# A change to a kernel

A Trainium2 kernel in raw Bass. Each change is traced through the code before it is run; then its result is given, and at the end why.

## The inputs

From the reference program:

~~~python
kernel_name = 'mk_decoder_preln_d2_seqx_r4_bd7a96'
~~~

The reference program's inputs, by name, type and shape:

~~~text
x: float32 [16, 256, 256]
ctx_1024: float32 [16, 77, 256]
mask_Bx1xSxS2_ff0: float32 [16, 1, 256, 77]
mask_SxS2_ik0: int32 [256, 77]
L0_attn_Wq: float32 [256, 256]
L0_attn_Wk: float32 [256, 256]
L0_attn_Wv: float32 [256, 256]
L0_attn_Wo: float32 [256, 256]
L0_attn_bo: float32 [256]
L0_xattn_wq: float32 [256, 16, 16]
L0_xattn_wk: float32 [256, 16, 16]
L0_xattn_wv: float32 [256, 16, 16]
L0_xattn_wo: float32 [16, 16, 256]
L0_ffn_gate_w: float32 [16, 256]
L0_ffn_w1: float32 [16, 256, 512]
L0_ffn_w2: float32 [16, 512, 256]
L1_attn_Wq: float32 [512, 256]
L1_attn_Wkv_down: float32 [64, 256]
L1_attn_Wk_up: float32 [512, 64]
L1_attn_Wv_up: float32 [512, 64]
L1_attn_Wo: float32 [256, 512]
L1_xattn_Wq: float32 [256, 256]
L1_xattn_bq: float32 [256]
L1_xattn_Wk: float32 [256, 256]
L1_xattn_bk: float32 [256]
L1_xattn_Wv: float32 [256, 256]
L1_xattn_bv: float32 [256]
L1_xattn_Wo: float32 [256, 256]
L1_xattn_bo: float32 [256]
L1_ffn_w_gate: float32 [768, 256]
L1_ffn_w_up: float32 [768, 256]
L1_ffn_w_down: float32 [256, 768]
~~~

## The kernel

This version passes the check below. Parts that the changes do not touch are left out, as marked.

~~~python
import numpy as np
import concourse.bass as bass
from concourse import mybir
from collections import namedtuple
from contextlib import ExitStack
F32 = mybir.dt.float32
BF16 = mybir.dt.bfloat16
I32 = mybir.dt.int32
U32 = mybir.dt.uint32
I16 = mybir.dt.int16
U16 = mybir.dt.uint16
ALU = mybir.AluOpType
ACT = mybir.ActivationFunctionType
AX = mybir.AxisListType
RMAX = bass.bass_isa.ReduceOp.max
B, S, D = 16, 256, 256
S2 = 77
H, HD = 16, 16
T = 512
NT = T // 128
NB = T // S
NG = B * S // T
E, TOPK = 16, 2
CAP = int(1.25 * B * S * TOPK / E)
SLOTS = E * CAP
FF0 = 512
H1, HD1 = 8, 64
LR = 64
FF1 = 768
FC = FF1 // 128
BLK = 32
LN_EPS = 1e-5
DEN_EPS = 1e-5
QMAX = 32767.0
WMAX = 7.0
def signals(nc, ctx, names):
    return namedtuple("Signals", names)(*[ctx.enter_context(nc.semaphore(name)) for name in names.split()])
def clear(nc, q):
    numbers = sorted(s.num for s in q)
    while numbers:
        run = 1
        while run < len(numbers) and numbers[run] == numbers[0] + run:
# ... lines 43 to 49 stand in the diff
    return ap.unsqueeze(axis).broadcast_to(shape)
class Norm:
    def __init__(self, nc, ctx, tag):
        sb = lambda name, shape: ctx.enter_context(nc.sbuf_tensor(f"{tag}_{name}", shape, F32))
        self.stats = sb("stats", [128, NT, 6])
        self.mv = sb("mean_var", [128, NT, 2])
        self.ve = sb("var_eps", [128, NT])
        self.rstd = sb("rstd", [128, NT])
        self.power = sb("power", [128, NT])
        self.h = sb("h", [128, NT, D])
    def vector(self, v, q, src, n, tiles=range(NT), before=None):
        self.moments(v, q, src, n, tiles, before)
        self.scale(v, q, src, n, tiles)
    def moments(self, v, q, src, n, tiles=range(NT), before=None):
        before = NT * n if before is None else before
        for j in tiles:
            v.bn_stats(self.stats[:, j, :], src[:, j, :]).then_inc(q.ln_stats, 1)
        v.wait_ge(q.ln_stats, before + len(tiles))
        for j in tiles:
            v.bn_aggr(self.mv[:, j, :], self.stats[:, j, :]).then_inc(q.ln_moments, 1)
        v.wait_ge(q.ln_moments, before + len(tiles))
        own = slice(tiles[0], tiles[-1] + 1)
        v.tensor_scalar(self.ve[:, own], self.mv[:, own, 1], LN_EPS, None, ALU.add).then_inc(q.ln_var, 1)
    def scale(self, v, q, src, n, tiles=range(NT)):
        v.wait_ge(q.ln_rstd, n + 1)
        for j in tiles:
            v.tensor_scalar(self.h[:, j, :], src[:, j, :], self.mv[:, j, 0:1], self.rstd[:, j:j + 1],
                            ALU.subtract, ALU.mult).then_inc(q.ln_h, 1)
    def gpsimd(self, g, q, n, tiles=range(NT)):
        own = slice(tiles[0], tiles[-1] + 1)
        g.wait_ge(q.ln_var, n + 1)
        g.tensor_tensor(self.rstd[:, own], self.ve[:, own], self.power[:, own], ALU.pow).then_inc(q.ln_rstd, 1)
    def tensor(self, p, q, n, banks, ident, before=None):
        before = NT * n if before is None else before
        for j in range(NT):
            p.wait_ge(q.ln_h, before + j + 1)
            for c in range(2):
                t = p.transpose(banks[c][:, 128 * j:128 * j + 128], self.h[:, j, 128 * c:128 * c + 128], ident)
        t.then_inc(q.hT_psum, 1)
    def scalar(self, a, q, n, banks, hT):
        a.wait_ge(q.hT_psum, n + 1)
        for c in range(2):
            a.activation(hT[:, c, :], banks[c][:, :], ACT.Copy).then_inc(q.hT_ready, 1)
def fill_selector(g, q, out, conditions):
# ... lines 94 to 103 left out
NEARLY = 6
# ... lines 105 to 128 left out
def layer0(nc, ctx, c, io, dr):
    st = ExitStack()
    with st:
        def sb(name, shape, dt=F32):
            return st.enter_context(nc.sbuf_tensor("a_" + name, shape, dt))
# ... lines 134 to 147 left out
        before = sb("before", [128, 128], BF16)
# ... lines 149 to 177 left out
        at = c.wgT[:, :, :].rearrange("p c n -> p (c n)")[:, 0:NT * D].rearrange("p (j n) -> p j n", j=NT)
# ... lines 179 to 194 left out
        ctx_x = [c.expert_x[:, 308 * k:308 * k + 308].rearrange("p (u b k) -> p u b k", u=2, b=NB) for k in range(NEARLY)]
# ... lines 196 to 216 left out
        q = signals(nc, st, "a_w a_pool a_dve xin_in xr_in ctx_in mask_in x2_stored stored zeroed "
# ... lines 218 to 220 left out
                            "made0 made1 made2 made3 kept0 kept1 kept2 kept3 l_in l_made l_kept l_out_kept")
# ... lines 222 to 227 left out
        y_rows = dr["x_a"].rearrange("(i j p) n -> i p j n", p=128, j=NT)
        ctx_cols = io["ctxT"].rearrange("(i b) (c p) k -> i c p b k", b=NB, p=128)
        mask_rows = io["mask_Bx1xSxS2_ff0"].rearrange("(i j p) k -> i p j k", p=128, j=NT)
        slot_rows = dr["slots_in"].rearrange("(a p r) n -> a p (r n)", p=128, r=4)
# ... lines 232 to 249 left out
            g, s = group_step(t)
            if s % 2 == 0 and there(g):
                front["lin", g, s // 2] = len(front)
            if s % 2 and there(g - 2):
                front["x", g - 2, s // 2] = len(front)
            for name, ahead in UNITS[s]:
                if there(g + ahead):
                    k = turn_of % 4
                    place[name, g + ahead] = (k, used[k])
                    used[k] += 1
                    turn_of += 1
        def bank(name, i):
            return P[4 + place[name, i][0]]
        def room(e, name, i):
            k, n = place[name, i]
            if n:
                e.wait_ge(kept[k], n)
        def full(name, i):
            return made[place[name, i][0]]
        def wait_full(e, name, i):
            k, n = place[name, i]
            e.wait_ge(made[k], n + 1)
        def freed(name, i):
            return kept[place[name, i][0]]
        def wait_kept(e, name, i):
            k, n = place[name, i]
            e.wait_ge(kept[k], n + 1)
        def position(h):
            return 4 * (h % 8 // 2) + 2 * (h // 8) + h % 2
        LATER = {79: "xk0", 80: "xv0 xk1", 82: "xv1", 83: "xm0", 84: "vo0", 85: "xm1 vo1", 86: "xk2 xv2", 87: "xk3",
                 91: "xv3", 92: "xm2", 93: "vo2", 95: "xm3 vo3 xk4 xv4 xk5 xv5 xm4 vo4 xm5 vo5"}
        later_units = [n for t in sorted(LATER) for n in LATER[t].split()]
        assert len(later_units) == 4 * NEARLY
        def later_at(t):
            return [(n[:2], int(n[2:])) for n in LATER.get(t, "").split()]
        def later_bank(name, j):
            return P[later_units.index(f"{name}{j}") % 4]
        def wait_later_kept(e, name, j):
            kind = [n for n in later_units if (n[:2] == "vo") == (name == "vo")]
            e.wait_ge(q.l_out_kept if name == "vo" else q.l_kept, kind.index(f"{name}{j}") + 1)
        def wait_later_made(e, name, j):
            e.wait_ge(q.l_made, later_units.index(f"{name}{j}") + 1)
        weights = ((wk, io["L0_attn_Wk"]), (wq, io["L0_attn_Wq"]), (wv, io["L0_attn_Wv"]),
                   (wo, io["L0_attn_Wo"]), (xwq, io["L0_xattn_wq"]), (xwk, io["L0_xattn_wk"]),
# ... lines 294 to 300 stand in the diff
                    s.dma_start(xin[:, :, :], x_rows[i]).then_inc(q.xin_in, 16)
                def fetch_residual(i):
                    s.dma_start(xr[:, :, :], x_rows[i]).then_inc(q.xr_in, 16)
                def fetch_context(i):
                    for u in range(2):
                        s.dma_start(ctxT[:, u, :, :], ctx_cols[i, u]).then_inc(q.ctx_in, 16)
                def fetch_mask(i):
                    s.dma_start(amask[i % 2][:, :, :], mask_rows[i]).then_inc(q.mask_in, 16)
                fetch(0)
                for dst, src in weights:
                    s.dma_start(dst[:, :, :], src.rearrange("(c p) n -> p c n", p=128)).then_inc(q.a_w, 16)
                s.dma_start(bo[:, :], io["L0_attn_bo"].unsqueeze(0).broadcast_to([128, D])).then_inc(q.a_w, 16)
                fetch_residual(0)
                fetch_context(0)
                fetch_mask(0)
                fetch_mask(1)
                for t in range(FIRST, LAST):
                    g, k = group_step(t)
                    if k == 1 and 1 <= g < 3:
                        if g == 1:
                            s.wait_ge(q.a_pool, NPOOL)
                        for a in range(NZ // 2 * (g - 1), NZ // 2 * g):
                            s.dma_start(slot_rows[a], zeros).then_inc(q.zeroed, 16)
                    if k == 5 and there(g + 3):
                        s.wait_ge(h_s[0], NT * (g + 3))
                        fetch(g + 3)
                    if k == 3 and g >= 1 and there(g):
                        wait_kept(s, "proj1", g - 1)
                        fetch_residual(g)
                    if k == 4 and g >= 1 and there(g):
                        wait_full(s, "xv", g - 1)
                        fetch_context(g)
                    if k == 0 and g >= 3 and there(g - 1):
                        s.wait_ge(q.front_kept, 4 * front["x", g - 3, NT - 1] + 4)
                        fetch_mask(g - 1)
                    if k == 6 and there(g - 3):
                        wait_kept(s, "xproj0", g - 3)
                        wait_kept(s, "xproj1", g - 3)
                        s.dma_start(y_rows[g - 3], x2[:, :, :]).then_inc(q.x2_stored, 16)
                    if k == 1 and g == NG:
                        wait_full(s, "val3", NG - 1)
                        for n, w in ctx_w.items():
                            s.dma_start(w, io["L1_xattn_" + n].rearrange("(c p) n -> p c n", p=128)).then_inc(q.l_in, 16)
                        s.dma_start(ctx_bo, io["L1_xattn_bo"].unsqueeze(0).broadcast_to([128, D])).then_inc(q.l_in, 16)
                        for n in ("bq", "bk", "bv"):
                            for u in range(2):
                                s.dma_start(c.second[n][:, u:u + 1], io["L1_xattn_" + n][128 * u:128 * u + 128].unsqueeze(1)).then_inc(q.l_in, 16)
                        for j in range(NEARLY):
                            for u in range(2):
                                s.dma_start(ctx_x[j][:, u, :, :], ctx_cols[j, u]).then_inc(q.l_in, 16)
                        for e in range(3):
                            load_expert(s, c, io, e)
                    if k == 0 and there(g - 5):
                        s.wait_ge(q.slots_ready, g - 4)
                        s.dma_start(dr["slot_g"][g - 5], slot_g[:, :, :].rearrange("p k j -> p (k j)")).then_inc(q.stored, 16)
                        s.dma_start(dr["wt"][g - 5], wt[:, :, :].rearrange("p k j -> p (k j)")).then_inc(q.stored, 16)
# ... lines 357 to 365 stand in the diff
            @block.gpsimd
            def _(g_):
                p = g_
                p.memset(minus[:, :], -0.5).then_inc(q.a_pool, 1)
                k = [q.a_pool, 1]
                fill_selector(p, k, headsel[:, :], [(0, 1, [[-16, 8]], ALU.is_ge), (15, -1, [[16, 8]], ALU.is_ge)])
                fill_selector(p, k, causal[:, :], [(0, -1, [[1, 128]], ALU.is_ge)])
                fill_selector(p, k, before[:, :], [(0, -1, [[1, 128]], ALU.is_gt)])
                p.iota(eid[:, :], [[1, E]], base=0, channel_multiplier=0, allow_small_or_imprecise_dtypes=True).then_inc(q.a_pool, 1)
                p.memset(eps[:, :], 0.0).then_inc(q.a_pool, 1)
                n = k[1] + 2
                for hh in range(4):
                    p.wait_ge(q.a_pool, n + hh)
                    p.affine_select(out=eps[:, :], in_=eps[:, :], pattern=[[0, 1]], base=-(32 * hh + HD), channel_multiplier=1,
                                    compare_op=ALU.not_equal, fill=DEN_EPS).then_inc(q.a_pool, 1)
                def clear_rooms():
                    for k in range(2):
                        p.memset(xvpad[k][:, :, :, :], 0.0).then_inc(q.a_pool, 1)
                        p.memset(state[k][:, :, :, :, :], 0.0).then_inc(q.a_pool, 1)
                    p.memset(vpad[1][:, :, :, :], 0.0).then_inc(q.a_pool, 1)
                    p.wait_ge(q.a_pool, NPOOL - 4)
                    for k in range(2):
                        p.memset(xvpad[k][:, :, :, HD:HD + 1], 1.0).then_inc(q.a_pool, 1)
                    p.memset(vpad[1][:, :, :, HD:HD + 1], 1.0).then_inc(q.a_pool, 1)
                    p.memset(h2[1][:, :, :], 0.0).then_inc(q.a_pool, 1)
                assert n + 13 == NPOOL
                def deviation(n, i):
                    p.wait_ge(var_s[n], i + 1)
                    p.tensor_tensor(rstd[n][:, :], ve[n][:, :], minus[:, :], ALU.pow).then_inc(rstd_s[n], 1)
                def one_of_two(i):
                    wait_kept(p, "k0", i)
                    wait_kept(p, "k1", i)
                    if i == 0:
                        p.wait_ge(q.a_dve, NDVE)
                    if i >= 2:
                        wait_full(p, "val3", i - 2)
                    for m in range(2):
                        for e in range(2):
                            p.tensor_scalar(pkm[i % 2][e][:, m, :], pk[:, m, :], parity[:, e:e + 1], 1.0, ALU.mult, ALU.mult).then_inc(q.km_ready, 1)
                def less_maximum(i, j):
                    n = NT * i + j
                    p.wait_ge(q.Lm_ready, n + 1)
                    p.tensor_tensor(L[n % 2][:, :, :], L[n % 2][:, :, :], bcast(Lm[n % 2][:, :], 2, S2), ALU.subtract).then_inc(q.sub_ready, 1)
# ... lines 409 to 414 left out
                def scatter(i, k):
# ... lines 416 to 419 left out
                    for j in range(NT):
                        p.indirect_dma_start(out=dr["slots_in"], out_offset=bass.IndirectOffsetOnAxis(ap=slot_s[:, k, j:j + 1], axis=0),
# ... lines 422 to 448 left out
            @block.tensor
            def _(p):
# ... lines 451 to 609 left out
                def context_unit(name, j):
                    n = later_units.index(f"{name}{j}")
                    B_ = later_bank(name, j)
                    if n == 0:
                        p.wait_ge(q.l_in, 16 * (11 + 2 * NEARLY))
# ... lines 615 to 627 left out
                    x.then_inc(q.l_made, 1)
# ... lines 629 to 757 left out
            @block.scalar
# ... lines 759 to 911 left out
            @block.vector
            def _(v):
# ... lines 914 to 1021 left out
                def weigh(i):
# ... lines 1023 to 1036 left out
                    if i:
                        v.wait_ge(q.stored, 32 * i)
# ... lines 1039 to 1121 left out
def share(nc, ctx, c):
    room = ctx.enter_context(nc.sbuf_tensor("shared", [128, 10240], F32))
    c.expert_w = [room[:, 2048 * k:2048 * k + 2048] for k in range(3)]
    c.expert_x = room[:, 6144:10240]
    c.arrived = signals(nc, ctx, "ew0 ew1 ew2 ex0 ex1 ex2 first0 first1 first2 first3 first4")
    c.first = (c.arrived.first0, c.arrived.first1, c.arrived.first2, c.arrived.first3, c.arrived.first4)
    def part(at, shape, dt=F32):
# ... lines 1129 to 1142 left out
    pre["slot"] = [ctx.enter_context(nc.sbuf_tensor(f"slot_{k}", [128, TOPK * NT], I32)) for k in range(2)]
    pre["wt"] = [ctx.enter_context(nc.sbuf_tensor(f"wt_{k}", [128, TOPK * NT], F32)) for k in range(2)]
    for n in ("bq", "bk", "bv"):
        pre[n] = ctx.enter_context(nc.sbuf_tensor("second_" + n, [128, 2], F32))
# ... lines 1147 to 1153 left out
    c.second_signals = signals(nc, ctx, "c_w slot0_in slot1_in x0_in x1_in c_ctx_in")
# ... lines 1155 to 1162 left out
def load_slots(s, c, dr, e):
    rows = dr["slots_in"].rearrange("(e j p) d -> e p j d", p=128, j=CAP // 128)[e]
    s.dma_start(slots_of(c, e % 3), rows).then_inc((c.arrived.ex0, c.arrived.ex1, c.arrived.ex2)[e % 3], 16)
def load_first_slots(s, c, dr):
    rows = dr["slots_in"].rearrange("(e j p) d -> e p j d", p=128, j=CAP // 128)[0]
# ... lines 1168 to 1179 left out
        s.dma_start(pre["wdn"][:, :, LR * k:LR * k + LR], io["L1_attn_Wkv_down"].rearrange("(c p) n -> p c n", p=128)).then_inc(done, 16)
    for n, name in (("xwqT", "Wq"), ("xwk", "Wk"), ("xwv", "Wv"), ("xwo", "Wo")):
        s.dma_start(pre[n], io["L1_xattn_" + name].rearrange("(c p) n -> p c n", p=128)).then_inc(done, 16)
    s.dma_start(pre["bo"], io["L1_xattn_bo"].unsqueeze(0).broadcast_to([128, D])).then_inc(done, 16)
    s.dma_start(pre["imask"], io["mask_SxS2_ik0"].rearrange("(j p) k -> p j k", p=128)).then_inc(done, 16)
def fetch_second(s, c, dr, i):
    pre, sq, k = c.second, c.second_signals, i % 2
    r_in, x_in = (sq.slot0_in, sq.slot1_in)[k], (sq.x0_in, sq.x1_in)[k]
    s.dma_start(pre["slot"][k][:, :], dr["slot_g"][i]).then_inc(r_in, 16)
    s.dma_start(pre["wt"][k][:, :], dr["wt"][i]).then_inc(x_in, 16)
    s.dma_start(pre["xin"][k], dr["x_a"].rearrange("(i j p) n -> i p j n", p=128, j=NT)[i]).then_inc(x_in, 16)
def fetch_second_context(s, c, io):
    cols = io["ctxT"].rearrange("(i b) (c p) k -> i p c b k", b=NB, p=128)
    for i in range(NEARLY, NG):
        for u in range(2):
            s.dma_start(c.second["ctxT"][i - NEARLY][:, u, :, :], cols[i][:, u]).then_inc(c.second_signals.c_ctx_in, 16)
def experts(nc, ctx, c, io, dr):
    st = ExitStack()
    with st:
        def sb(name, shape, dt=F32):
            return st.enter_context(nc.sbuf_tensor("b_" + name, shape, dt))
        P = c.banks
        ident = c.ident[:, :]
        RT = CAP // 128
        HC = CAP // 2
        HN = 2 * FF0 // 128
        w1 = [c.expert_w[k][:, 0:1024].rearrange("p (c f) -> p c f", c=2) for k in range(3)]
        w2 = [c.expert_w[k][:, 1024:2048].rearrange("p (c d) -> p c d", c=4) for k in range(3)]
        X = [slots_of(c, k) for k in range(3)]
        XT = [sb(f"XT_{k}", [128, 2, CAP]) for k in range(2)]
        G = [sb(f"G_{k}", [128, 4, CAP]) for k in range(2)]
        Y = [sb(f"Y_{k}", [128, RT, D]) for k in range(2)]
        W = [sb(f"w_rows_{k}", [128, FF1 * D // 128 // BLK, BLK]) for k in range(3)]
        Wi = sb("w_int", [128, FF1 * D // 128 // BLK, BLK], I16)
        wa = sb("w_amax", [128, FF1 * D // 128 // BLK])
        wi = sb("w_inv", [128, FF1 * D // 128 // BLK])
        WT = [w[:, :, :].rearrange("p c n -> p (c n)") for w in (c.wuT, c.wgT, c.wdT)]
        out_rows = dr["slots_out"].rearrange("(e j p) d -> e p j d", p=128, j=RT)
        q = signals(nc, st, "xT_psum xT_ready g_psum g_ready y_psum y_ready b_out0 b_out1 w_in w_steps wt_psum wt_ready")
        w_there = (c.arrived.ew0, c.arrived.ew1, c.arrived.ew2)
        x_there = (c.arrived.ex0, c.arrived.ex1, c.arrived.ex2)
        left = (q.b_out0, q.b_out1)
        NTURN = 2 * FC // 4
# ... lines 1223 to 1228 stand in the diff
                for e in range(E):
                    if e + 3 < E:
                        s.wait_ge(q.xT_psum, RT * (e + 1))
                        load_slots(s, c, dr, e + 3)
                    if e < E - 1:
                        s.wait_ge(q.y_ready, RT * (e + 1))
                        s.dma_start(out_rows[e], Y[e % 2][:, :, :]).then_inc(left[e % 2], 16)
                    if e + 3 < E:
                        load_expert(s, c, io, e + 3)
                    if e == E - 3:
                        load_second_projections(s, c, io)
                    if e == E - 2:
                        s.wait_ge(q.xT_psum, RT * E)
                        fetch_second(s, c, dr, 0)
                        load_second_weights(s, c, io)
                        fetch_second(s, c, dr, 1)
                        fetch_second_context(s, c, io)
                for j in range(RT):
                    s.wait_ge(q.y_ready, RT * (E - 1) + j + 1)
                    s.dma_start(out_rows[E - 1][:, j, :], Y[(E - 1) % 2][:, j, :]).then_inc(left[(E - 1) % 2], 16)
                s.wait_ge(left[0], 16 * (E // 2))
                s.wait_ge(left[1], 16 * (E // 2 - 1 + RT))
            @block.tensor
            def _(p):
                def by_width(e, j):
                    n = RT * e + j
                    k = e % 3
                    if e == 0:
                        p.wait_ge(c.first[j], 16)
                    elif j == 0:
                        p.wait_ge(x_there[k], 16 * (e // 3 + (0 if k == 0 else 1)))
                    if n >= 2:
                        p.wait_ge(q.xT_ready, n - 1)
                    for u in range(2):
                        t = p.transpose(P[n % 2][:, 128 * u:128 * u + 128], X[k][:, j, 128 * u:128 * u + 128], ident)
                    t.then_inc(q.xT_psum, 1)
                def hidden(e, n):
                    m, f = n // 4, n % 4
                    if n == 0:
                        p.wait_ge(w_there[e % 3], 32 * (e // 3 + 1))
                    if f == 0:
                        p.wait_ge(q.xT_ready, RT * e + (3 if m == 0 else RT))
                    if HN * e + n >= 2:
# ... lines 1272 to 1311 left out
            @block.scalar
# ... lines 1313 to 1322 left out
            @block.vector
# ... lines 1324 to 1367 left out
def layer1(nc, ctx, c, io, dr):
    st = ExitStack()
    with st:
        def sb(name, shape, dt=F32):
            return st.enter_context(nc.sbuf_tensor("c_" + name, shape, dt))
        P = c.banks
        ident = c.ident[:, :]
        HW = H1 * HD1
        NP = H1 // 2
        NS = NB * NP
        KX = NB * S2
        pre = c.second
        aT, wqn, won, wkn, wvn, wdn = pre["aT"], pre["wqn"], pre["won"], pre["wkn"], pre["wvn"], pre["wdn"]
        wa = sb("wa", [128, 2, NP, 2, LR])
        wb = sb("wb", [128, NP, D])
        xwqT, xwk, xwv, xwo = (pre[n] for n in ("xwqT", "xwk", "xwv", "xwo"))
        bq, bk, bv = pre["bq"], pre["bk"], pre["bv"]
        bo, imask = pre["bo"], pre["imask"]
        keep = sb("keep", [128, NB, S2])
        pen = sb("pen", [128, NB, S2])
        minus = sb("minus", [128, NT])
        slot, wt, xin = pre["slot"], pre["wt"], pre["xin"]
        rows = [c.expert_w[0].rearrange("p (k j d) -> p k j d", k=TOPK, j=NT), sb("rows_1", [128, TOPK, NT, D])]
        x3 = [sb(f"x3_{k}", [128, NT, D]) for k in range(3)]
        x4 = [sb(f"x4_{k}", [128, NT, D]) for k in range(2)]
        x5 = sb("x5", [128, NT, D])
        h = [sb(f"h_{n}", [128, NT, D]) for n in range(3)]
        stats = [sb(f"stats_{n}", [128, NT, 6]) for n in range(3)]
        mv = [sb(f"mean_var_{n}", [128, NT, 2]) for n in range(3)]
        ve = [sb(f"var_eps_{n}", [128, NT]) for n in range(3)]
        rstd = [sb(f"rstd_{n}", [128, NT]) for n in range(3)]
        shift = [sb(f"shift_{n}", [128, NT]) for n in range(3)]
        hT0 = sb("hT0", [128, 2, T])
        hT = sb("hT", [128, 2, T])
        latT = [sb(f"latT_{k}", [128, T]) for k in range(2)]
        lat = [sb(f"lat_{k}", [128, NT, LR]) for k in range(2)]
        qT = [sb(f"qT_{k}", [128, NP, T]) for k in range(2)]
        nmax = [sb(f"nmax_{k}", [128, 2, 2]) for k in range(2)]
        sums = [sb(f"sums_{k}", [128, 2, 2]) for k in range(2)]
        rsum = [sb(f"rsum_{k}", [128, 2, 2]) for k in range(2)]
        pr = [sb(f"pr_{k}", [128, 2, 2, S]) for k in range(2)]
        PT = [sb(f"PT_{k}", [128, 2, 2, S]) for k in range(2)]
        ctxT = pre["ctxT"]
        later = c.later
        xm, vo = later.xm, later.vo
        kbT = [sb(f"kbT_{k}", [128, 2, NB, S2]) for k in range(NG - NEARLY)]
        vbT = [sb(f"vbT_{k}", [128, 2, NB, S2]) for k in range(NG - NEARLY)]
        pen2 = sb("pen2", [128, NB, NB, S2])
        L = sb("L", [128, NT, S2])
        xmax = sb("xmax", [128, NT])
        xsum = sb("xsum", [128, NT])
        xr = sb("xr", [128, NT])
        xPT = sb("xPT", [S2, T])
        amax = sb("amax", [128, 1])
        q = signals(nc, st, "c_pool c_dve rows0 rows1 stored "
                            "absorb_psum absorb_kept mixed st0 st1 st2 mo0 mo1 mo2 ve0 ve1 ve2 rs0 rs1 rs2 h0 h1 h2 sh0 sh1 sh2 "
                            "s_psum nmax_ready exp_ready rsum_ready pr_ready pt_psum PTa_ready PTd_ready a_psum aT_ready "
                            "l_made l_kept l_out_kept kept_dve L_kept L_ready xmax_ready xe_ready xr_ready  amax_part amax_ready "
                            "made0 made1 made2 kept0 kept1 kept2")
        sq = c.second_signals
        r_in, x_in, rows_in = (sq.slot0_in, sq.slot1_in), (sq.x0_in, sq.x1_in), (q.rows0, q.rows1)
        stat_s, mom_s, var_s, rstd_s, h_s = ((q.st0, q.st1, q.st2), (q.mo0, q.mo1, q.mo2), (q.ve0, q.ve1, q.ve2),
                                             (q.rs0, q.rs1, q.rs2), (q.h0, q.h1, q.h2))
        shift_s = (q.sh0, q.sh1, q.sh2)
        made, kept = (q.made0, q.made1, q.made2), (q.kept0, q.kept1, q.kept2)
        x5_rows = dr["x_c"].rearrange("(i j p) n -> i p j n", p=128, j=NT)
        FIRST = -3 * NS + 6
        def group_step(t):
            return t // NS, t % NS
        def there(i):
            return 0 <= i < NG
        UNITS = {0: (("xturn", -2, 1), ("q3", 0, 1), ("xout0", -2, 2), ("xout1", -2, 2)),
                 1: (("turn0a", 1, 1), ("turn0b", 1, 1)),
                 2: (("project1", -1, 1),),
                 3: (("lat", 1, 1),),
                 4: (("turn2a", -2, 1), ("turn2b", -2, 1), ("latk", 1, 1), ("q0", 1, 1)),
                 5: (("q1", 1, 1), ("turn1a", -1, 1), ("turn1b", -1, 1)),
                 6: (("q2", 1, 1), ("xs", -1, 1)),
                 7: (("project0", 0, 1),)}
        Z = NG - 1
        TAIL = NS * Z + NS - 1
        TAIL_UNITS = (("project0", Z, 1), ("xturn", Z - 1, 1), ("xout0", Z - 1, 2), ("project1", Z, 1), ("norm1_0", Z, 1), ("xout1", Z - 1, 2),
                      ("xs_0", Z, 1), ("norm1_1", Z, 1), ("xturn_0", Z, 1), ("xs_1", Z, 1), ("xout0", Z, 2), ("xturn_1", Z, 1), ("xout1", Z, 2),
                      ("turn2a", Z - 1, 1), ("turn2b", Z - 1, 1), ("norm2_0", Z, 1), ("norm2_1", Z, 1))
        place, used, filled = {}, [0, 0, 0], [0, 0, 0]
        turn_of = 0
        def give(name, i, n):
            k = turn_of % 3
            place[name, i] = (k, used[k], filled[k])
            used[k] += 1
            filled[k] += n
        for t in range(FIRST, TAIL):
            g, s = group_step(t)
            for name, ahead, n in UNITS[s]:
                if there(g + ahead):
                    give(name, g + ahead, n)
                    turn_of += 1
        for name, i, n in TAIL_UNITS:
            give(name, i, n)
            turn_of += 1
        after = {name: n for units in UNITS.values() for name, _, n in units}
        after.update({name: n for name, _, n in TAIL_UNITS})
        def rows_of(part):
            return range(NT) if part is None else range(2 * part, 2 * part + 2)
        def slice_of(part):
            return slice(0, NT) if part is None else slice(2 * part, 2 * part + 2)
        def turn_no(i, part):
            return i + 1 + (part or 0)
        def rows_done(i, part):
            return NT * i + (NT if part is None else 2 * part + 2)
        def bank(name, i):
            return P[5 + place[name, i][0]]
        def room(e, name, i):
            k, _, n = place[name, i]
            if n:
                e.wait_ge(kept[k], n)
        def full(name, i):
            return made[place[name, i][0]]
        def wait_full(e, name, i):
            k, n, _ = place[name, i]
            e.wait_ge(made[k], n + 1)
        def freed(name, i):
            return kept[place[name, i][0]]
        def wait_kept(e, name, i, parts=None):
# ... lines 1492 to 1498 stand in the diff
                    if g - 2 == Z:
                        for b in range(NB):
                            wait_kept(s, f"xout{b}", Z)
                            s.dma_start(x5_rows[Z][:, 2 * b:2 * b + 2, :], x4[Z % 2][:, 2 * b:2 * b + 2, :]).then_inc(q.stored, 16)
                    elif there(g - 2):
                        wait_kept(s, "xout0", g - 2)
                        wait_kept(s, "xout1", g - 2)
                        s.dma_start(x5_rows[g - 2], x5[:, :, :]).then_inc(q.stored, 16)
                    if there(g + 4):
                        s.wait_ge(q.mixed, 2 * NT * (g + 3))
                        fetch_second(s, c, dr, g + 4)
                s.wait_ge(q.stored, 16 * (NG + NB - 1))
            @block.gpsimd
            def _(p):
                p.memset(minus[:, :], -0.5).then_inc(q.c_pool, 1)
                p.wait_ge(q.c_pool, 1)
                def gather(i, m):
                    k = i % 2
                    if m == 0:
                        p.wait_ge(r_in[k], 16 * (i // 2 + 1))
                        if i >= 2:
                            p.wait_ge(q.mixed, 2 * NT * (i - 1))
                    p.indirect_dma_start(out=rows[k][:, m // NT, m % NT, :], out_offset=None, in_=dr["slots_out"],
                                         in_offset=bass.IndirectOffsetOnAxis(ap=slot[k][:, m:m + 1], axis=0),
                                         bounds_check=SLOTS - 1, oob_is_err=False).then_inc(rows_in[k], 16)
                def deviation(n, i, part=None):
                    own = slice_of(part)
                    p.wait_ge(var_s[n], turn_no(i, part))
                    p.tensor_tensor(rstd[n][:, own], ve[n][:, own], minus[:, own], ALU.pow).then_inc(rstd_s[n], 1)
                for t in range(FIRST, TAIL + 1):
                    g, s = group_step(t)
                    if s == 0 and there(g + 1):
                        deviation(0, g + 1)
                    if s == 3 and there(g - 2):
                        deviation(2, g - 2)
                    if s == 4 and there(g - 1):
                        deviation(1, g - 1)
                    if there(g):
                        k = t % 2
                        p.wait_ge(q.rsum_ready, t + 1)
                        for e in range(2):
                            for u in range(2):
                                p.tensor_scalar(pr[k][:, e, u, :], pr[k][:, e, u, :], rsum[k][:, e, u:u + 1], 1.0,
# ... lines 1542 to 1553 left out
            @block.tensor
            def _(p):
                p.wait_ge(sq.c_w, 16 * NLOAD)
# ... lines 1557 to 1570 left out
                p.wait_ge(sq.c_ctx_in, 32 * (NG - NEARLY))
                for k in range(NG - NEARLY):
                    context_columns(p, P[2 * k], xwk, ctxT[k]).then_inc(q.l_made, 1)
                    context_columns(p, P[2 * k + 1], xwv, ctxT[k]).then_inc(q.l_made, 1)
                for k in range(NG - NEARLY):
                    p.wait_ge(q.l_kept, 2 * k + 2)
                    context_scores(p, P[2 * k], xwqT, bq, kbT[k]).then_inc(q.l_made, 1)
                    context_outputs(p, P[2 * k + 1], xwo, vbT[k]).then_inc(q.l_made, 1)
                def scores(t):
                    g, s = group_step(t)
                    b, m = s // NP, s % NP
                    if t == 0:
                        p.wait_ge(q.l_kept, 3 * (NG - NEARLY))
                        p.wait_ge(q.l_out_kept, NG - NEARLY)
# ... lines 1585 to 1764 left out
            @block.scalar
            def _(a):
# ... lines 1767 to 1776 left out
                for k in range(NG - NEARLY):
                    a.wait_ge(q.l_made, 2 * k + 1)
                    keep_context(a, kbT[k], P[2 * k], bk).then_inc(q.l_kept, 1)
                    a.wait_ge(q.l_made, 2 * k + 2)
                    keep_context(a, vbT[k], P[2 * k + 1], bv).then_inc(q.l_kept, 1)
                for k in range(NG - NEARLY):
                    a.wait_ge(q.l_made, 2 * (NG - NEARLY) + 2 * k + 1)
                    a.activation(later.scores_row[NEARLY + k], P[2 * k][:, 0:3 * KX], ACT.Copy).then_inc(q.l_kept, 1)
# ... lines 1785 to 1882 left out
            @block.vector
            def _(v):
                v.memset(c.amax[:, :], 0.0).then_inc(q.c_dve, 1)
                v.wait_ge(sq.c_w, 16 * NLOAD)
                v.tensor_scalar(keep[:, :, :], imask[:, :, :], 0.0, HD ** -0.5, ALU.not_equal, ALU.mult).then_inc(q.c_dve, 1)
                v.wait_ge(q.c_dve, 2)
                v.tensor_scalar(pen[:, :, :], keep[:, :, :], HD ** -0.5, 1e9 * HD ** 0.5, ALU.subtract, ALU.mult).then_inc(q.c_dve, 1)
                def late_context():
                    for k in range(NG - NEARLY):
                        v.wait_ge(q.l_made, 2 * (NG - NEARLY) + 2 * k + 2)
                        v.tensor_tensor(vo[NEARLY + k], P[2 * k + 1][0:S2, :].rearrange("p (b n) -> p b n", b=NB), bcast(bo[0:S2, :], 1, NB),
# ... lines 1894 to 1907 left out
                def mix(i, k):
                    if k == 0:
                        v.wait_ge(x_in[i % 2], 32 * (i // 2 + 1))
                        v.wait_ge(rows_in[i % 2], 16 * TOPK * NT * (i // 2 + 1))
# ... lines 1912 to 1944 left out
                def penalties(i):
                    if i == 0:
                        v.wait_ge(q.c_dve, 3)
                    if i == NEARLY:
                        v.wait_ge(q.l_kept, 3 * (NG - NEARLY))
# ... lines 1950 to 1984 left out
                def add_context(i, parts=(0, 1)):
                    if 0 in parts:
# ... lines 1987 to 1989 left out
                        if i:
                            v.wait_ge(q.stored, 16 * i)
# ... lines 1992 to 2090 left out
        clear(nc, sq)
def feed_forward(nc, ctx, c, io, dr, out):
    st = ExitStack()
    with st:
        def sb(name, shape, dt=F32):
            return st.enter_context(nc.sbuf_tensor("d_" + name, shape, dt))
# ... lines 2097 to 2100 left out
        W = 2 * T
# ... lines 2102 to 2118 left out
        sq = [spare[:, W:W + T].bitcast(U16), sb("sig_int", [128, W], U16)[:, :]]
# ... lines 2120 to 2122 left out
        u_room = [sig.bitcast(I16)[:, W * k:W * k + W] for k in range(2)] + [sq[1].bitcast(I16)]
# ... lines 2124 to 2158 left out
        x_rows = dr["x_c"].rearrange("(i j p) n -> i p j n", p=128, j=NT)
        out_rows = out.rearrange("(i j p) n -> i p j n", p=128, j=NT)
        q = signals(nc, st, "max_made max_turned peak_made peak_spread scale_steps scaled xi_ready xq_ready unit_made unit_kept bank_free "
# ... lines 2162 to 2165 left out
        with nc.Block() as block:
            @block.sync
# ... lines 2168 to 2181 left out
            @block.gpsimd
            def _(p):
                for n in range(NTILE):
# ... lines 2185 to 2187 left out
                    p.tensor_scalar(sq[n % 2], sig, 65536.0, 1.0, ALU.mult, ALU.mult).then_inc(q.sq_ready, 1)
            @block.tensor
# ... lines 2190 to 2236 left out
            @block.scalar
# ... lines 2238 to 2300 left out
            @block.vector
            def _(v):
# ... lines 2303 to 2342 left out
                def activate(n):
                    v.wait_ge(q.gi_ready, n + 1)
                    v.wait_ge(q.sq_ready, n + 1)
                    v.tensor_tensor(tile(n), pair(sq[n % 2]), pair(gi[n % 3]), ALU.mult).then_inc(q.act_ready, 1)
# ... lines 2347 to 2407 left out
                    product(n)
                    if r == 0:
                        make_unit("o", (scale["a"][:, :], scale["u"][:, :]))
                    product_magnitude(n)
                    if r + 2 < NTILE and IN_TURN[r + 2] in A_ON_DVE:
                        a_integers(IN_TURN[r + 2])
                v.wait_ge(q.prod_part, len(PRODUCT_KEPT))
                v.wait_ge(q.prod_ready, NTILE)
                largest("o")
                find_peak("o")
                make_scale("o")
                def scale_piece(j):
                    v.wait_ge(q.oi_ready, j + 1)
                    v.tensor_scalar(raw[:, :, 128 * j:128 * j + 128], pieces(o_room[j]), scale["o"][:, :], None, ALU.mult).then_inc(q.of_ready, 1)
                def scale_tile(n):
                    room = pair(o_room[(n + 1) % NO])
                    if n in IN_BANKS:
                        v.wait_ge(q.oi_ready, NT + IN_BANKS.index(n) + 1)
                    else:
                        k = later.index(n)
                        v.wait_ge(q.ui_again, k + 1)
                        v.wait_ge(q.ai_again, k + 1)
                        v.wait_ge(q.of_ready, n + 1 - FT)
                        v.scalar_tensor_tensor(room, pair(a_room[k % NI]), inv["o"][:, :], pair(u_room[k % NI]), ALU.mult, ALU.mult).then_inc(q.o_again, 1)
                        v.wait_ge(q.o_again, k + 1)
                    v.tensor_scalar(tile(n), room, scale["o"][:, :], None, ALU.mult).then_inc(q.of_ready, 1)
                for j in range(NT):
                    scale_piece(j)
                for n in range(FT, 2 * FT):
                    scale_tile(n)
                for g in range(NG):
                    v.wait_ge(arrived[g], 16)
                    for j in range(NT):
                        n = NT * g + j
                        v.wait_ge(q.y_psum, n + 1)
                        v.tensor_tensor(xin[g][:, j, :], P[n % 8][:, 0:D], xin[g][:, j, :], ALU.add).then_inc(q.y_ready, 1)
                        if j < FT and g + 2 < NG:
                            scale_tile(FT * (g + 2) + j)
        clear(nc, q)
class Common:
    pass
def program(nc, io, dr, out):
    ctx = ExitStack()
    with ctx:
        c = Common()
        c.banks = [ctx.enter_context(nc.psum_tensor(f"bank{k}", [128, 512], F32)) for k in range(8)]
        c.scattered = ctx.enter_context(nc.semaphore("scattered"))
        c.gathered = ctx.enter_context(nc.semaphore("gathered"))
        c.ident = ctx.enter_context(nc.sbuf_tensor("ident", [128, 128], F32))
        with ExitStack() as once:
            q = signals(nc, once, "ident_made")
            with nc.Block() as block:
                @block.gpsimd
                def _(g):
                    g.memset(c.ident[:, :], 0.0).then_inc(q.ident_made, 1)
                    g.wait_ge(q.ident_made, 1)
                    g.affine_select(out=c.ident[:, :], in_=c.ident[:, :], pattern=[[-1, 128]], base=0, channel_multiplier=1,
                                    compare_op=ALU.not_equal, fill=1.0).then_inc(q.ident_made, 1)
            clear(nc, q)
        c.wuT = ctx.enter_context(nc.sbuf_tensor("wuT", [128, 2, FF1], F32))
        c.wgT = ctx.enter_context(nc.sbuf_tensor("wgT", [128, 2, FF1], F32))
        c.wdT = ctx.enter_context(nc.sbuf_tensor("wdT", [128, FC, D], F32))
        c.hT_all = ctx.enter_context(nc.sbuf_tensor("hT_all", [128, 2, B * S], F32))
        c.amax = ctx.enter_context(nc.sbuf_tensor("amax_all", [128, 1], F32))
        with ExitStack() as layers:
            share(nc, layers, c)
            layer0(nc, ctx, c, io, dr)
            experts(nc, ctx, c, io, dr)
            layer1(nc, ctx, c, io, dr)
        feed_forward(nc, ctx, c, io, dr, out)
def kernel(**inputs):
    import numpy as _np
    import concourse.bacc as _bacc
    from concourse import mybir as _mybir
    from concourse.bass_utils import run_bass_kernel_spmd as _run
    t = {k: _np.asarray(v) for k, v in inputs.items()}
    lay = {k: v for k, v in t.items()}
    lay["x"] = t["x"].reshape(B * S, D)
    lay["ctxT"] = t["ctx_1024"].transpose(0, 2, 1)
    lay["mask_Bx1xSxS2_ff0"] = t["mask_Bx1xSxS2_ff0"].reshape(B * S, S2)
    del lay["ctx_1024"]
    for k in ("L0_attn_Wq", "L0_attn_Wk", "L0_attn_Wv", "L0_attn_Wo", "L0_ffn_gate_w",
              "L1_attn_Wkv_down", "L1_attn_Wo", "L1_xattn_Wq"):
        lay[k] = t[k].T
    for k in ("wq", "wk", "wv"):
        lay["L0_xattn_" + k] = t["L0_xattn_" + k].reshape(D, D)
    lay["L0_xattn_wo"] = t["L0_xattn_wo"].reshape(D, D)
    nc = _bacc.Bacc("TRN2", target_bir_lowering=False, num_devices=1)
    arrays, io = {}, {}
    for k, v in lay.items():
        arrays[k] = _np.ascontiguousarray(v)
        io[k] = nc.dram_tensor(k, v.shape, _mybir.dt.from_np(v.dtype), kind="ExternalInput").ap()
    f32, i32 = _mybir.dt.float32, _mybir.dt.int32
    dr = {}
    for k, shape, dt in (("x_a", (B * S, D), f32), ("x_c", (B * S, D), f32), ("slots_in", (SLOTS, D), f32),
                         ("slots_out", (SLOTS, D), f32), ("slot_g", (NG, 128, TOPK * NT), i32),
                         ("wt", (NG, 128, TOPK * NT), f32)):
        dr[k] = nc.dram_tensor("t_" + k, shape, dt, kind="Internal").ap()
    out = nc.dram_tensor("out", (B * S, D), f32, kind="ExternalOutput").ap()
    program(nc, io, dr, out)
    r = _run(nc, [arrays], core_ids=[0])
    return r.results[0]["out"].reshape(B, S, D)
~~~

## The check

Each version is built for the chip and then run in the instruction-level simulator with its race detector on. The run must end, and the outputs must be finite and agree with the reference within bounds. A version can fail by a data race, a semaphore race, a deadlock, NaN or inf, wrong values, a read of memory that it has not written, or a refusal by the build. The simulator fills memory that was never written with NaN and refuses most reads of bytes that still belong to an earlier tile.

## Change 1, to the kernel above

~~~diff
--- before.py
+++ after.py
@@ -43,7 +43,7 @@
             run += 1
         nc.gpsimd.sem_clear(range(numbers[0], numbers[0] + run))
         numbers = numbers[run:]
-    nc.all_engine_barrier()
+    nc.all_engine_barrier(sem_only=True)
 def bcast(ap, axis, n):
     shape = list(ap.shape)
     shape.insert(axis, n)
@@ -294,7 +294,7 @@
                    (xwv, io["L0_xattn_wv"]), (xwo, io["L0_xattn_wo"]), (wg, io["L0_ffn_gate_w"]))
         NLOAD = len(weights) + 1
         NDVE, NROUTER, NPOOL = 7, 20, 23
-        with nc.Block() as block:
+        with nc.Block(no_gpsimd_drain=True) as block:
             @block.sync
             def _(s):
                 def fetch(i):
@@ -357,9 +357,6 @@
                 s.wait_ge(scattered, 16 * TOPK * NT * NG)
                 wait_later_made(s, "xv", 4)
                 load_first_slots(s, c, dr)
-                s.wait_ge(q.l_made, 4 * NEARLY)
-                load_slots(s, c, dr, 1)
-                load_slots(s, c, dr, 2)
                 s.wait_ge(q.x2_stored, 16 * NG)
                 s.wait_ge(q.stored, 32 * NG)
                 s.wait_ge(q.mask_in, 16 * NG)
@@ -1223,6 +1220,8 @@
         with nc.Block() as block:
             @block.sync
             def _(s):
+                load_slots(s, c, dr, 1)
+                load_slots(s, c, dr, 2)
                 for k, (name, r) in enumerate((("L1_ffn_w_up", FC), ("L1_ffn_w_gate", FC), ("L1_ffn_w_down", D // 128))):
                     s.dma_start(W[k][:, :, :].rearrange("p a b -> p (a b)").rearrange("p (r n) -> p r n", r=r),
                                 io[name].rearrange("(r p) n -> p r n", p=128)).then_inc(q.w_in, 16)
@@ -1492,7 +1491,7 @@
             k, _, n = place[name, i]
             e.wait_ge(kept[k], n + (parts or after[name]))
         NLOAD = NSECOND
-        with nc.Block() as block:
+        with nc.Block(no_gpsimd_drain=True) as block:
             @block.sync
             def _(s):
                 for g in range(-2, NG + 3):
~~~

### Trace

1. The hunks.
 - `clear`: the closing `nc.all_engine_barrier()` takes `sem_only=True`. This affects every phase that calls it.
 - layer0: `nc.Block(no_gpsimd_drain=True)`. This touches the phase end, layer0's SBUF and its `q`.
 - layer0 sync: removes the wait `q.l_made >= 24` and `load_slots` for experts 1 and 2 (`X[1]`, `X[2]`, `ex1`, `ex2`, DRAM `slots_in`).
 - experts sync: the same two loads become the first instructions of the block.
 - layer1: `no_gpsimd_drain=True`.

2. Barrier after the clear. `nc.gpsimd.sem_clear(...)` runs on the Pool queue and the barrier follows it there. Could an engine of the next phase increment a reused number before the clear? Every engine must meet Pool's barrier signal, which Pool issues after its clears. A clear is sequencer work, and the Trainium skill's PSUM page separates sequencer-only from engine instructions: a trailing sequencer increment is no completion signal for engine work. So the question becomes whether engine work is still in flight at this barrier. Only the clears lie between the block's end and the barrier, and PE, ACT, DVE and SP still end the block in the ordinary way. Only Pool's work in layer0 and layer1 loses its drain, which steps 3 and 4 test.

3. layer0, Pool undrained. Which Pool work could outlive the block?
 - Setup: increments reach `a_pool` = 23. Sync executes `s.wait_ge(q.a_pool, NPOOL)` at g = 1, so all 23 are complete.
 - Scatters: NG = 16·256/512 = 8, so 2·4·8 = 64 DMAs at 16 each, 1024 in total. Sync keeps `s.wait_ge(scattered, 16 * TOPK * NT * NG)`, which is exactly 1024. By the DMA page of the Trainium skill a full count means that all data has landed. Their reads of `slot_s` and their source rows are therefore over before SP leaves the block.
 - `deviation`, `one_of_two` and `less_maximum` each carry an increment (`rstd_s`, `km_ready`, `sub_ready`). Their outputs `rstd`, `pkm` and `L` are inputs of attention and normalisation on other engines. The consumer waits are in left-out lines, so this closes only as far as printed. The scatter of group 7 depends on results downstream of the last such operations, and 1024 needs it.
 A clear overtaking a Pool increment would need an increment that nobody consumed. No printed one qualifies.

4. layer1, Pool undrained. Gathers: group i completes at `16 * TOPK * NT * (i // 2 + 1)` on `rows_in[i % 2]`. For i = 7 that is 128·4 = 512, and each parity receives 4 groups × 8 × 16 = 512. DVE's `mix` waits for it. `deviation` feeds `rstd`, and the final `pr` multiplication feeds the probability transposes. Sync finishes only at `q.stored >= 16 * (8 + 2 - 1)` = 144: seven whole stores plus two halves of group 7, which are 9 DMAs, 144. The last stores take `x4`, which comes after group 7's attention. The exact wait lines after `pr_ready` are left out, but the printed dataflow leaves no Pool operation dangling.

5. The removed wait on `l_made`. `ctx_x[k]` occupies floats 308k to 308k+307 of `expert_x`, so six fill 0 to 1847. The body of `slots_of` is left out. With CAP = 640 each X needs 5·256 = 1280 floats, and three need 3840 of 4096. If consecutive, X[1] would cover 1280–2559 and overlap `ctx_x[4]` and `ctx_x[5]`. The old wait guarded that PE read. Could the moved DMA overwrite them early? It is now issued in the next block, after PE has left layer0's block and after the barrier. The last units `xm5 vo5` come after `xv5`, and their `l_made` increments are awaited by the engine evacuating them (`wait_later_made`). The WAR is ordered.

6. `slots_in` read. Zeroing and scatters precede it: SP itself passed `scattered >= 1024` in layer0, and its later loads stay behind that in program order. `load_first_slots` keeps its `wait_later_made(s, "xv", 4)`, so expert 0 is unchanged.

7. Arrival counts. e = 1 and 2 wait `ex1`, `ex2` ≥ 16·(0+1) = 16, one load each. e = 4 waits 32, posted by `load_slots(e+3)` at e = 1 after `q.xT_psum >= 10`. e = 3 waits `ex0` ≥ 16, posted by the load at trip 0. `arrived` belongs to `share`, so no clear of layer0's `q` touches it. The last trip with e + 3 < 16 is e = 12, loading expert 15. There is no deadlock: the moved loads have no wait in front, and the `W` loads only follow them.

8. Weighing. The riskiest access is the DMA into `X[1]` over `ctx_x[4..5]`; the layer0 block boundary orders it. The undrained Pool is covered by `scattered` = 1024 and `rows_in` = 512, with some doubt left for omitted consumers. No fault is found, so the forecast is a pass.

Verdict before the run: it passes the check (chance of passing: 82 in 100).

### Result

The version failed with a semaphore race.

~~~text
SemaphoreRace: Pool (I-18139) drains, which waits for semaphore $191  to reach 512, the software DGE's count for the DMAs it queued on it, but the semaphore is at 0 after being decremented or cleared by Pool (I-16300) without a dma_reset: on hardware Pool is still waiting (dma_reset the semaphore before clearing it).
~~~

## Trying a fix

Pool's drain I-18139 expects 512 on $191, but Pool's clear I-16300 has already zeroed it. In layer1, `gather` queues 8 indirect DMAs per group; each of `rows0` and `rows1` serves 4 groups, so 4·8·16 = 512. $191 is therefore one of these two. `mix` sees the full count, but that wait does not settle Pool's own software-DGE account. The change's `no_gpsimd_drain=True` on layer1 lets `clear(nc, q)` zero both semaphores with that account open, and the next drain, likely feed_forward's, waits forever on hardware. The account must be drained before the clear, at layer1's block end. Layer0 can stay undrained: its scatters count on `scattered`, created in `program` outside `q`, which no printed line clears, so experts' drain finds 1024.

~~~diff
--- before.py
+++ after.py
@@ -1492,5 +1492,5 @@
             e.wait_ge(kept[k], n + (parts or after[name]))
         NLOAD = NSECOND
-        with nc.Block(no_gpsimd_drain=True) as block:
+        with nc.Block() as block:
             @block.sync
             def _(s):
~~~

With the ordinary block end, Pool drains while `rows0` and `rows1` both stand at 512, and only then does `clear` zero them, as in the version that passed. The sem-only barrier, layer0's undrained block and the moved loads stay. No count or space changes. The remaining risk is a second fault in those kept lines that the first message hid; `scattered` keeping its 1024 argues against one of the same kind. Chance of passing: 87 in 100.

The patched version passed the check.

The pass confirms that draining Pool before layer1's clear removes the fault; nothing ran on a chip. The patch cures it and gives up the undrained layer1 block. "The account must be drained before the clear" is too strong: the message also allows a `dma_reset`, and holding both semaphores beside `c.scattered` would keep their count. Layer1's `clear(nc, q)` is not printed, so citing it is an inference from the message, which names a decrement or clear by Pool, and from the pass. The claim about layer0 also rests on left-out lines: neither the scatters' increment nor the line that ties `scattered` to `c.scattered` is printed.

## Why change 1 failed

The rule comes from the message: a Pool drain compares a software-DGE semaphore with the count of the DMAs queued on it, so the semaphore must not be cleared or decremented between those DMAs and that drain without a `dma_reset`. Before the change, layer1's plain `nc.Block()` drained Pool ahead of the clear. On hardware, the message says, Pool would still be waiting, a hang (not run). The gathered data is not at issue.

The trace in hindsight. Step 4 had the exact number: "each parity receives 4 groups × 8 × 16 = 512". It then closed because `mix` waits for the gathers, taking the missing drain to matter only for unfinished work. It never asked what a later drain would compare with 512 after the clear.

Step 2 had already narrowed the test to "whether engine work is still in flight at this barrier", which leaves out the count that a later drain waits for. Step 3 made the same assumption in "A clear overtaking a Pool increment would need an increment that nobody consumed": here every gather's increment had arrived and been waited for, and the clear itself was the fault. Step 8 repeats it in "The undrained Pool is covered by `scattered` = 1024 and `rows_in` = 512", which shows only that the DMAs had finished. It looks for the risk among memory accesses, and the fault was not one.

The printed code showed the contrast. `c.scattered` is made on `ctx` in `program`, outside every phase's `q`, while `rows0 rows1` stood in layer1's `q`, made with `signals(nc, st, ...)`. Of the two blocks that the change left undrained, the patched version accordingly drains only layer1 again. feed_forward still has a plain `nc.Block()`, where a later drain was to be expected.

The arithmetic of steps 3, 4 and 7 recounts correctly.

To carry over. When a change drops the Pool drain from a block that queues software-DGE DMAs, or moves a clear ahead of that drain, list the semaphores those DMAs increment and check that none is cleared or decremented before the next Pool drain without a `dma_reset`, even if every DMA has already been waited for.
